# A change to a kernel

A Trainium2 kernel in Tile for eight cores. Each change is traced through the code before it is run; then its result is given, and at the end why.

## The kernel

This version passes the check below.

~~~python
import numpy as np
import ml_dtypes
import concourse.bass as bass
import concourse.tile as tile
from concourse import mybir
from concourse.libnrt import PhysicalAddress, get_dma_mask_from_physical, logical_to_physical_core_id
F32 = mybir.dt.float32
BF = mybir.dt.bfloat16
ALU = mybir.AluOpType
ACT = mybir.ActivationFunctionType
AX = mybir.AxisListType
NB = 4
NEG = -1.0e30
STAGGER = 14
def input_shard_spec():
    s = ("core_a", "core_b", "hbm")
    return {"x": (s, None, None), "ctx_4096": (s, None, None)}
def _dft_tables():
    l = np.arange(128)
    f, fi, h = np.arange(65), np.arange(1, 64), np.arange(64) + 0.5
    def c(ff):
        return np.cos(2 * np.pi * np.outer(ff, l) / 128)
    def s(ff):
        return -np.sin(2 * np.pi * np.outer(ff, l) / 128)
    def clamp(m):
        m = m.copy()
        m[:, 127] -= m.sum(1)
        return m
    w = np.full((65, 1), 2.0)
    w[0] = w[64] = 1.0
    g = np.vstack([w * c(f), 2 * s(fi)]) / 128
    go = 2 / 128 * np.vstack([c(h), s(h)])
    half = np.zeros((128, 128))
    half[127, :] = 0.5
    return [
        np.vstack([c(f), s(fi)]).T, np.vstack([s(f), c(fi)]).T,
        np.vstack([c(f), c(fi)]).T, np.vstack([s(f), -s(fi)]).T,
        clamp(np.vstack([c(h), c(h)])).T, clamp(np.vstack([s(h), -s(h)])).T,
        np.vstack([c(f), -s(fi)]).T, np.vstack([s(f), -c(fi)]).T,
        np.vstack([c(h), -s(h)]).T, np.vstack([s(h), -c(h)]).T,
        g, 0.5 * g, 0.5 * go, half, np.eye(128),
    ]
def _tables():
    dft = np.concatenate(_dft_tables(), axis=1)
    p = np.arange(128)
    h, t = p // 16, p % 16
    sel = np.zeros((128, 16, 128))
    for i in range(16):
        sel[:, i, :] = (t[:, None] == i) & (h[:, None] == p[None, :] // 16)
    key = np.arange(32)
    mask = np.where((key[None] >= t[:, None]) & (key[None] <= t[:, None] + 15), 0.0, NEG)
    hm = (h[:, None] == np.arange(8)[None]).astype(float)
    rest = np.concatenate([sel.reshape(128, -1), mask, hm], axis=1)
    return dft.astype(ml_dtypes.bfloat16), rest.astype(ml_dtypes.bfloat16)
def kernel(tc, ins, outs):
    nc = tc.nc
    out = outs[0]
    V, S, G, T = nc.vector, nc.scalar, nc.gpsimd, nc.tensor
    dft_np, rest_np = _tables()
    dft_d = nc.inline_tensor(dft_np, name="dft_tab")
    rest_d = nc.inline_tensor(rest_np, name="rest_tab")
    from contextlib import ExitStack
    es = ExitStack()
    with es:
        cst = es.enter_context(tc.tile_pool(name="cst", bufs=1))
        psA_pool = es.enter_context(tc.tile_pool(name="psA", bufs=3, space=bass.MemoryType.PSUM))
        psB_pool = es.enter_context(tc.tile_pool(name="psB", bufs=2, space=bass.MemoryType.PSUM))
        sm = es.enter_context(tc.tile_pool(name="sm", bufs=3))
        def psA():
            return psA_pool.tile([128, 1024], F32, name="psA", tag="psA")
        def psB():
            return psB_pool.tile([128, 512], F32, name="psB", tag="psB")
        def psBb():
            return psB_pool.tile([128, 1024], BF, name="psBb", tag="psB")
        xs, cs = [], []
        dft = cst.tile([128, 15 * 128], BF, name="dft")
        rest = cst.tile([128, 16 * 128 + 40], BF, name="rest")
        for b in range(NB):
            xb = cst.tile([128, 1024], BF, name=f"x{b}")
            cb = cst.tile([128, 1040], BF, name=f"c{b}")
            xs.append(xb)
            cs.append(cb)
        nc.sync.dma_start(out=xs[0][:], in_=ins["x"][0])
        nc.scalar.dma_start(out=dft[:], in_=dft_d[:])
        nc.sync.dma_start(out=cs[0][:, 8:1032], in_=ins["ctx_4096"][0])
        for b in range(1, NB):
            nc.sync.dma_start(out=xs[b][:], in_=ins["x"][b])
            nc.sync.dma_start(out=cs[b][:, 8:1032], in_=ins["ctx_4096"][b])
        for b in range(NB):
            G.memset(cs[b][:, 0:8], 0.0)
            G.memset(cs[b][:, 1032:1040], 0.0)
        MA, MC, MB, MD, MBo, MDo, ME, MF, MEo, MFo, MG, MGe, MGo, MH, ID = [
            dft[:, i * 128:(i + 1) * 128] for i in range(15)]
        NS = 2
        kps = [cst.tile([128, 1040], BF, name=f"kp{i}") for i in range(NS)]
        ptbd = [cst.tile([128, 16, 4, 128], BF, name=f"ptbd{i}") for i in range(NS)]
        vz = [cst.tile([128, 16, 8, 32], BF, name=f"vz{i}") for i in range(NS)]
        for i in range(NS):
            G.memset(ptbd[i][:], 0.0)
            G.memset(vz[i][:], 0.0)
            G.memset(kps[i][:, 0:8], 0.0)
            G.memset(kps[i][:, 1032:1040], 0.0)
        recv = [nc.dram_tensor(f"recv_buf{b}", [8, 128, 1024], BF) for b in range(NB)]
        bqko = cst.tile([128, 3], BF, name="bqko")
        brow = cst.tile([1, 1024], BF, name="brow")
        bvraw = cst.tile([1, 128], BF, name="bvraw")
        ones = cst.tile([1, 128], BF, name="ones")
        onec = cst.tile([128, 1], BF, name="onec")
        V.memset(onec[:], 1.0)
        mhalf = cst.tile([128, 1], F32, name="mhalf")
        V.memset(mhalf[:], -0.5)
        A0T = cst.tile([128, 8, 136], BF, name="A0T")
        WbT = cst.tile([128, 8, 1024], BF, name="WbT")
        B0T = cst.tile([128, 1024], BF, name="B0T")
        A1T = cst.tile([128, 8, 68], BF, name="A1T")
        B1T = cst.tile([64, 1024], BF, name="B1T")
        wT = cst.tile([128, 4, 128], BF, name="wT")
        bia = cst.tile([128, 3], F32, name="bia")
        vedge = cst.tile([1, 2, 4, 32], BF, name="vedge")
        hmf = cst.tile([128, 8], F32, name="hmf")
        wk = es.enter_context(tc.tile_pool(name="wk", bufs=2))
        w1 = es.enter_context(tc.tile_pool(name="w1", bufs=1))
        A0raw = wk.tile([128, 1024], BF, name="A0raw", tag="q")
        A1raw = wk.tile([64, 1024], BF, name="A1raw", tag="q")
        W0raw = wk.tile([8, 1024], BF, name="W0raw", tag="P")
        W1raw = wk.tile([4, 1024], BF, name="W1raw", tag="P")
        B0raw = wk.tile([128, 8, 8, 16], BF, name="B0raw", tag="rex")
        B1raw = wk.tile([128, 8, 4, 16], BF, name="B1raw", tag="rex")
        wqkvo = wk.tile([128, 4, 128], BF, name="wqkvo", tag="o")
        Wbraw = w1.tile([128, 8, 1024], BF, name="Wbraw", tag="qb")
        nc.scalar.dma_start(out=A0raw[:], in_=ins["L0_ffn_A_stack"].rearrange("e r d -> (e r) d"))
        nc.scalar.dma_start(out=W0raw[:], in_=ins["L0_ffn_W_router"][:, :])
        nc.scalar.dma_start(out=Wbraw[:], in_=ins["L0_ffn_W_base"].rearrange("(n p) d -> p n d", p=128))
        nc.scalar.dma_start(out=brow[:], in_=ins["L0_ffn_b_base"].rearrange("(a d) -> a d", a=1))
        for e in range(8):
            nc.gpsimd.dma_start(out=B0raw[:, :, e, :], in_=ins["L0_ffn_B_stack"][e].rearrange("(n p) r -> p n r", p=128))
        nc.scalar.dma_start(out=rest[:], in_=rest_d[:])
        for i, n in enumerate(["q", "k", "v", "o"]):
            nc.scalar.dma_start(out=wqkvo[:, i, :], in_=ins["L1_xattn_W" + n][:, :])
        for i, n in enumerate(["q", "k", "o"]):
            nc.scalar.dma_start(out=bqko[:, i:i + 1], in_=ins["L1_xattn_b" + n].rearrange("(d a) -> d a", a=1))
        nc.scalar.dma_start(out=bvraw[:], in_=ins["L1_xattn_bv"].rearrange("(a d) -> a d", a=1))
        nc.scalar.dma_start(out=A1raw[:], in_=ins["L1_ffn_A"].rearrange("e r d -> (e r) d"))
        nc.scalar.dma_start(out=W1raw[:], in_=ins["L1_ffn_Wr"][:, :])
        for e in range(4):
            nc.gpsimd.dma_start(out=B1raw[:, :, e, :], in_=ins["L1_ffn_B"][e].rearrange("(n p) r -> p n r", p=128))
        def windows(t):
            a = t[:, 0:1024]
            return bass.AP(a.tensor, a.offset, [list(a.ap[0]), [16, 64], [1, 32]])
        V.memset(ones[:], 1.0)
        V.memset(vedge[:], 1.0)
        V.memset(vedge[:, 0, 0, 0:8], 0.0)
        V.memset(vedge[:, 1, 3, 24:32], 0.0)
        S.mul(bia[:, 0:1], bqko[:, 0:1], 0.25)
        S.copy(bia[:, 1:3], bqko[:, 1:3])
        sel = rest[:, 0:2048].rearrange("p (t c) -> p t c", t=16)
        mask = rest[:, 2048:2080]
        S.copy(hmf[:], rest[:, 2080:2088])
        def tr(ps, src, m):
            T.transpose(ps, src, ID[:m, :m])
        def weights():
            yield
            pst = psBb()
            for n in range(8):
                tr(pst[:, n * 128:(n + 1) * 128], A0raw[:, n * 128:(n + 1) * 128], 128)
            S.copy(A0T[:, :, 0:128], pst[:].rearrange("p (n c) -> p n c", n=8))
            yield
            pst = psBb()
            for n in range(8):
                tr(pst[:, n * 8:(n + 1) * 8], W0raw[:, n * 128:(n + 1) * 128], 8)
            S.copy(A0T[:, :, 128:136], pst[:, 0:64].rearrange("p (n c) -> p n c", n=8))
            for d in range(8):
                yield
                pst = psBb()
                for n in range(8):
                    tr(pst[:, n * 128:(n + 1) * 128], Wbraw[:, n, d * 128:(d + 1) * 128], 128)
                S.copy(WbT[:, d, :], pst[:])
            yield
            pst = psBb()
            for n in range(8):
                tr(pst[:, n * 128:(n + 1) * 128], B0raw[:, n, :, :].rearrange("p e r -> p (e r)"), 128)
            S.copy(B0T[:], pst[:])
            yield
            pst = psBb()
            for n in range(4):
                tr(pst[:, n * 128:(n + 1) * 128], wqkvo[:, n, :], 128)
            S.copy(wT[:], pst[:, 0:512].rearrange("p (n c) -> p n c", n=4))
            yield
            pst = psBb()
            for n in range(8):
                tr(pst[:, n * 64:(n + 1) * 64], A1raw[:, n * 128:(n + 1) * 128], 64)
            S.copy(A1T[:, :, 0:64], pst[:, 0:512].rearrange("p (n c) -> p n c", n=8))
            yield
            pst = psBb()
            for n in range(8):
                tr(pst[:, n * 4:(n + 1) * 4], W1raw[:, n * 128:(n + 1) * 128], 4)
            S.copy(A1T[:, :, 64:68], pst[:, 0:32].rearrange("p (n c) -> p n c", n=8))
            yield
            pst = psBb()
            for n in range(8):
                tr(pst[0:64, n * 128:(n + 1) * 128], B1raw[:, n, :, :].rearrange("p e r -> p (e r)"), 128)
            S.copy(B1T[:], pst[0:64, :])
        def mm2(ps, lhsT, rhs, start, stop):
            for j in range(2):
                T.matmul(ps[:, j * 512:(j + 1) * 512], lhsT, rhs[:, j * 512:(j + 1) * 512], start=start, stop=stop)
        def layernorm(src, dst):
            st = sm.tile([128, 2, 6], F32, name="st")
            mv = sm.tile([128, 2], F32, name="mv")
            rs = sm.tile([128, 1], F32, name="rs")
            for j in range(2):
                V.bn_stats(out=st[:, j, :], in_=src[:, j * 512:(j + 1) * 512])
            V.bn_aggr(out=mv[:], in_=st[:])
            G.tensor_scalar(rs[:], mv[:, 1:2], 1e-5, None, ALU.add)
            G.tensor_tensor(rs[:], rs[:], mhalf[:], ALU.pow)
            V.tensor_scalar(dst, src, mv[:, 0:1], rs[:, 0:1], ALU.subtract, ALU.mult)
        def l0_attn(b):
            x, c = xs[b], cs[b][:, 8:1032]
            xn = wk.tile([128, 1024], BF, name="xn")
            layernorm(x[:], xn[:])
            yield
            sp = []
            for m in (MB, MD, MBo, MDo):
                p = psA()
                mm2(p, m, c, True, True)
                t = wk.tile([128, 1024], BF, name=f"sp{len(sp)}")
                S.copy(t[:], p[:])
                sp.append(t)
                yield
            Bt, Dt, Bo, Do = sp
            pr = []
            for m, t in ((MA, Bt), (MC, Dt)):
                p = psA()
                mm2(p, m, xn, True, True)
                q = wk.tile([128, 1024], BF, name=f"pr{len(pr)}", tag=f"pw{len(pr)}")
                V.tensor_tensor(q[:], p[:], t[:], ALU.mult)
                pr.append(q)
                yield
            cor = psA()
            for k in range(8):
                sl = slice(k * 128, (k + 1) * 128)
                T.matmul(cor[:, sl], pr[0][:, sl], MG, start=True, stop=False)
                T.matmul(cor[:, sl], pr[1][:, sl], MG, start=False, stop=True)
            top = sm.tile([128, 8, 8], F32, name="top")
            cr = wk.tile([128, 8, 128], F32, name="cr", bufs=1)
            v9 = sm.tile([128, 8], F32, name="v9")
            nv1 = sm.tile([128, 8], F32, name="nv1")
            ssum = sm.tile([128, 8], F32, name="ssum")
            rsum = sm.tile([128, 8], F32, name="rsum")
            e = wk.tile([128, 8, 128], F32, name="e", bufs=1)
            w = wk.tile([128, 8, 128], BF, name="w")
            for k in range(8):
                V.max(out=top[:, k, :], in_=cor[:, k * 128:(k + 1) * 128])
            V.tensor_scalar(nv1[:], top[:, :, 0], -1.0, None, ALU.mult)
            yield
            for k in range(8):
                S.activation(e[:, k, :], cor[:, k * 128:(k + 1) * 128], ACT.Exp, bias=nv1[:, k:k + 1])
                V.match_replace(out=cr[:, k, :], in_to_replace=top[:, k, :], in_values=cor[:, k * 128:(k + 1) * 128], imm_value=-3.0e38)
            yield
            V.tensor_reduce(v9[:], cr[:], AX.X, ALU.max)
            for k in range(8):
                V.scalar_tensor_tensor(w[:, k, :], cor[:, k * 128:(k + 1) * 128], v9[:, k:k + 1], e[:, k, :], ALU.is_ge, ALU.mult, accum_out=ssum[:, k:k + 1])
            V.reciprocal(rsum[:], ssum[:])
            yield
            for k in range(8):
                V.tensor_scalar(w[:, k, :], w[:, k, :], rsum[:, k:k + 1], None, ALU.mult)
            pt = psBb()
            for k in range(8):
                tr(pt[:, k * 128:(k + 1) * 128], w[:, k, :], 128)
            wt = wk.tile([128, 1024], BF, name="wt", tag="w")
            S.copy(wt[:], pt[:])
            yield
            prs = []
            for m, t in ((ME, Bt), (MF, Dt), (MEo, Bo), (MFo, Do)):
                p = psA()
                mm2(p, m, wt, True, True)
                q = wk.tile([128, 1024], BF, name=f"pw{len(prs)}")
                V.tensor_tensor(q[:], p[:], t[:], ALU.mult)
                prs.append(q)
                yield
            p = psA()
            mm2(p, ID, x, True, False)
            mm2(p, MH, c, False, False)
            for i, m in enumerate((MGe, MGe, MGo, MGo)):
                mm2(p, m, prs[i], False, i == 3)
            S.copy(x[:], p[:])
            yield
        def transpose_x(xn):
            pt = psBb()
            for k in range(8):
                tr(pt[:, k * 128:(k + 1) * 128], xn[:, k * 128:(k + 1) * 128], 128)
            xT = wk.tile([128, 8, 128], BF, name="xT")
            S.copy(xT[:], pt[:].rearrange("p (n c) -> p n c", n=8))
            return xT
        def moe_gate(hl, E, scale):
            nh = E * 16
            lg = sm.tile([128, 8], F32, name="lg")
            if E < 8:
                V.memset(lg[:], NEG)
            V.tensor_copy(lg[:, 0:E], hl[:, nh:nh + E])
            t8 = sm.tile([128, 8], F32, name="t8")
            V.max(out=t8[:], in_=lg[:])
            nm = sm.tile([128, 1], F32, name="nm")
            V.tensor_scalar(nm[:], t8[:, 0:1], -1.0, None, ALU.mult)
            ex = sm.tile([128, 8], F32, name="ex")
            S.activation(ex[:], lg[:], ACT.Exp, bias=nm[:, 0:1])
            g = sm.tile([128, 8], F32, name="g")
            gs = sm.tile([128, 1], F32, name="gs")
            V.scalar_tensor_tensor(g[:], lg[:], t8[:, 1:2], ex[:], ALU.is_ge, ALU.mult, accum_out=gs[:])
            gr = sm.tile([128, 1], F32, name="gr")
            V.reciprocal(gr[:], gs[:])
            V.tensor_scalar(g[:], g[:], gr[:, 0:1], scale, ALU.mult, ALU.mult)
            h = sm.tile([128, E, 16], BF, name=f"h{E}")
            V.tensor_tensor(h[:], hl[:, 0:nh].rearrange("p (e r) -> p e r", e=E), g[:, 0:E].unsqueeze(2).broadcast_to([128, E, 16]), ALU.mult)
            pt = psBb()
            tr(pt[0:nh, 0:128], h[:].rearrange("p e r -> p (e r)"), 128)
            hT = sm.tile([nh, 128], BF, name=f"hT{E}")
            V.tensor_copy(hT[:], pt[0:nh, 0:128])
            return hT
        def l0_ffn(b, x1):
            xn = wk.tile([128, 1024], BF, name="xn")
            layernorm(x1[:], xn[:])
            yield
            xT = transpose_x(xn)
            yield
            hl = psB()
            for k in range(8):
                T.matmul(hl[:, 0:136], xT[:, k, :], A0T[:, k, :], start=(k == 0), stop=(k == 7))
            hT = moe_gate(hl, 8, 2.0)
            yield
            p = psA()
            for k in range(8):
                mm2(p, xT[:, k, :], WbT[:, k, :], k == 0, False)
            mm2(p, ID, x1, False, False)
            mm2(p, ones[:], brow, False, False)
            mm2(p, hT[:], B0T, False, True)
            S.copy(x1[:], p[:])
            yield
        def l1_attn(b, x2):
            cpad = cs[b]
            vzb, ptb = vz[b % NS], ptbd[b % NS]
            kp = kps[b % NS]
            p = psA()
            mm2(p, wT[:, 1, :], cpad[:, 8:1032], True, True)
            S.activation(kp[:, 8:1032], p[:], ACT.Identity, bias=bia[:, 1:2])
            cw = w1.tile([128, 64, 32], BF, name="cw")
            G.tensor_copy(cw[:], windows(cpad))
            yield
            for g in range(4):
                pv = psB()
                for i in range(4):
                    tl = g * 4 + i
                    o = pv[:, i * 128:(i + 1) * 128]
                    lh = cw[:, tl * 4:tl * 4 + 4, :].rearrange("p n k -> p (n k)")
                    lv = ones[:] if 0 < tl < 15 else vedge[:, tl // 15].rearrange("p n k -> p (n k)")
                    T.matmul(o, lh, wT[:, 2, :], start=True, stop=False)
                    T.matmul(o, lv, bvraw[:], start=False, stop=True)
                pvr = pv[:].rearrange("p (i h two d) -> p i h two d", i=4, two=2, d=16)
                for par in range(2):
                    S.copy(vzb[:, g * 4:(g + 1) * 4, par::2, par * 16:par * 16 + 16], pvr[:, :, :, par, :])
                yield
            xn = wk.tile([128, 1024], BF, name="xn")
            layernorm(x2[:], xn[:])
            yield
            p = psA()
            mm2(p, wT[:, 0, :], xn, True, True)
            q = wk.tile([128, 1024], BF, name="q")
            S.activation(q[:], p[:], ACT.Identity, bias=bia[:, 0:1], scale=0.25)
            qb = w1.tile([128, 64, 8, 16], BF, name="qb")
            for h in range(8):
                (V if h < 5 else G).tensor_scalar(qb[:, :, h, :], q[:].rearrange("p (n t) -> p n t", t=16), hmf[:, h:h + 1], None, ALU.mult)
            yield
            nm = sm.tile([128, 64], BF, name="nmx")
            P = wk.tile([128, 64, 32], BF, name="P")
            for hf in range(2):
                p = psA()
                for j in range(2):
                    for n in range(16):
                        bl = hf * 32 + j * 16 + n
                        T.matmul(p[:, j * 512 + n * 32:j * 512 + n * 32 + 32], qb[:, bl, :, :].rearrange("p h t -> p (h t)"), kp[:, bl * 16:bl * 16 + 32], start=(n == 0), stop=False, skip_group_check=True)
                    T.matmul(p[:, j * 512:(j + 1) * 512], ID, mask.unsqueeze(1).broadcast_to([128, 16, 32]), start=False, stop=False, skip_group_check=True)
                V.tensor_reduce(nm[:, hf * 32:hf * 32 + 32], p[:].rearrange("p (n k) -> p n k", k=32), AX.X, ALU.max, negate=True)
                for j in range(2):
                    o = hf * 32 + j * 16
                    T.matmul(p[:, j * 512:(j + 1) * 512], ID, nm[:, o:o + 16].unsqueeze(2).broadcast_to([128, 16, 32]), start=False, stop=True, skip_group_check=True)
                S.activation(P[:, hf * 32:hf * 32 + 32, :], p[:].rearrange("p (n k) -> p n k", k=32), ACT.Exp)
                yield
            for hf in range(2):
                pt = psBb()
                for i in range(8):
                    tl = hf * 8 + i
                    tr(pt[:, i * 128:(i + 1) * 128], P[:, tl * 4:tl * 4 + 4, :].rearrange("p n k -> p (n k)"), 128)
                for g in range(4):
                    src = pt[32 * g:32 * g + 32, :].rearrange("p (i c) -> p i c", i=8)
                    dst = ptb[32 * g:32 * g + 32, hf * 8:hf * 8 + 8, g, :]
                    if g % 2 == 0:
                        V.tensor_copy(dst, src)
                    else:
                        S.copy(dst, src)
                yield
            ss = sm.tile([128, 64], F32, name="ss")
            rsb = sm.tile([128, 64], BF, name="rsb")
            pss = psB()
            for bl in range(64):
                T.matmul(pss[:, bl:bl + 1], ptb[:, bl // 4, bl % 4, :], onec[:], start=True, stop=True)
            V.reciprocal(ss[:], pss[:, 0:64])
            G.tensor_copy(rsb[:], ss[:])
            yield
            pa = psA()
            for tl in range(16):
                for h in range(8):
                    T.matmul(pa[32 * (h // 2):32 * (h // 2) + 32, tl * 64:(tl + 1) * 64], vzb[:, tl, h, :], ptb[:, tl, :, h * 16:(h + 1) * 16],
                             start=(h % 2 == 0), stop=(h % 2 == 1), skip_group_check=True)
            pe = psA()
            for t in range(16):
                T.matmul(pe[:, t * 64:(t + 1) * 64], sel[:, t, :], rsb[:], start=True, stop=True)
            rex = wk.tile([128, 64, 16], BF, name="rex")
            S.copy(rex[:], pe[:].rearrange("p (t n) -> p n t", t=16))
            at = wk.tile([128, 1024], BF, name="at", tag="q")
            V.tensor_tensor(at[:], pa[:], rex[:].rearrange("p n t -> p (n t)"), ALU.mult)
            yield
            p = psA()
            mm2(p, wT[:, 3, :], at, True, False)
            mm2(p, ID, x2, False, True)
            S.activation(x2[:], p[:], ACT.Identity, bias=bia[:, 2:3])
            yield
        def l1_ffn(b, x3, os):
            xn = wk.tile([128, 1024], BF, name="xn")
            layernorm(x3[:], xn[:])
            yield
            xT = transpose_x(xn)
            yield
            hl = psB()
            for k in range(8):
                T.matmul(hl[:, 0:68], xT[:, k, :], A1T[:, k, :], start=(k == 0), stop=(k == 7))
            hT = moe_gate(hl, 4, 4.0)
            yield
            p = psA()
            mm2(p, ID, x3, True, False)
            mm2(p, hT[:], B1T, False, True)
            o = wk.tile([128, 1024], BF, name="o")
            S.copy(o[:], p[:])
            os[b] = o
            yield
        def route(arm, rank):
            src = arm.logical - arm.logical % 8 + rank
            me = logical_to_physical_core_id(src, arm.node_id_4, trn_type="TRN2")
            to = logical_to_physical_core_id(src - rank, arm.node_id_4, trn_type="TRN2")
            return PhysicalAddress.from_phys(to), get_dma_mask_from_physical(me, to)
        outv = out.rearrange("(r b) l d -> b r l d", b=NB)
        with tc.collective(replica_groups=[list(range(8))], shared_outs=[r[:] for r in recv], sems=NB) as cc:
            os = {}
            def batch(b):
                yield from l0_attn(b)
                yield from l0_ffn(b, xs[b])
                yield from l1_attn(b, xs[b])
                yield from l1_ffn(b, xs[b], os)
                if b < NB - 1:
                    inc = cc.remote_dma_broadcast_einops(recv[b][:], os[b][:], remote_sem=cc.sems[b], repeat="R p f -> S R p f")
                    cc.wait_inc(cc.sems[b], inc, acquire=[recv[b][:]])
                    nc.sync.dma_start(out=outv[b], in_=recv[b][:])
            wgen = weights()
            gens = [batch(b) for b in range(NB)]
            done = [False] * NB
            tick = 0
            while not all(done):
                for b in range(NB):
                    if tick >= STAGGER * b and not done[b]:
                        done[b] = next(gens[b], "end") == "end"
                for _ in range(2):
                    next(wgen, None)
                tick += 1
            o = os[NB - 1]
            b = NB - 1
            nc.sync.dma_start(out=out[b], in_=o[:])
            for arm in tc.SwitchCoreId([mybir.EngineType.Pool, mybir.EngineType.SP], n=256):
                rank = arm.logical % 8
                if rank == 0:
                    total = sum(bin(route(arm, r)[1]).count("1") for r in range(1, 8))
                    cc.wait_inc(cc.sems[b], total, acquire=[recv[b][:]])
                    nc.sync.dma_start(out=outv[b, 1:8], in_=recv[b][1:8])
                else:
                    dst, msk = route(arm, rank)
                    cc.remote_dma(recv[b][rank], o[:], remote_sem=cc.sems[b], pid=dst.pnc, routing_id=dst.rid, dma_engine_mask=msk)
~~~

## The check

Each version is built for the chip and then run in the instruction-level simulator with its race detector on. The run must end, and the outputs must be finite and agree with the reference within bounds. A version can fail by a data race, a semaphore race, a deadlock, NaN or inf, wrong values, a read of memory that it has not written, or a refusal by the build. The simulator fills memory that was never written with NaN and refuses most reads of bytes that still belong to an earlier tile. Tile gives a tile its slot at its first write; tiles of one tag take their slots in the order in which the code first writes them, while other ready work may be reordered; a deadlock over slots is found when the kernel is built.

## Change 1, to the kernel above

~~~diff
--- before.py
+++ after.py
@@ -45,12 +45,15 @@
     p = np.arange(128)
     h, t = p // 16, p % 16
     sel = np.zeros((128, 16, 128))
+    selb = np.zeros((128, 16, 128))
     for i in range(16):
         sel[:, i, :] = (t[:, None] == i) & (h[:, None] == p[None, :] // 16)
+        selb[:64, i, :] = np.arange(64)[:, None] == 4 * i + p[None, :] // 32
     key = np.arange(32)
     mask = np.where((key[None] >= t[:, None]) & (key[None] <= t[:, None] + 15), 0.0, NEG)
-    hm = (h[:, None] == np.arange(8)[None]).astype(float)
-    rest = np.concatenate([sel.reshape(128, -1), mask, hm], axis=1)
+    hm = ((h % 4)[:, None] == np.arange(4)[None]).astype(float)
+    og = (p[:, None] // 32 == np.arange(4)[None]).astype(float)
+    rest = np.concatenate([sel.reshape(128, -1), selb.reshape(128, -1), mask, np.tile(mask.T, (4, 1)), hm, og], axis=1)
     return dft.astype(ml_dtypes.bfloat16), rest.astype(ml_dtypes.bfloat16)
 def kernel(tc, ins, outs):
     nc = tc.nc
@@ -74,7 +77,7 @@
             return psB_pool.tile([128, 1024], BF, name="psBb", tag="psB")
         xs, cs = [], []
         dft = cst.tile([128, 15 * 128], BF, name="dft")
-        rest = cst.tile([128, 16 * 128 + 40], BF, name="rest")
+        rest = cst.tile([128, 4264], BF, name="rest")
         for b in range(NB):
             xb = cst.tile([128, 1024], BF, name=f"x{b}")
             cb = cst.tile([128, 1040], BF, name=f"c{b}")
@@ -96,8 +99,6 @@
         ptbd = [cst.tile([128, 16, 4, 128], BF, name=f"ptbd{i}") for i in range(NS)]
         vz = [cst.tile([128, 16, 8, 32], BF, name=f"vz{i}") for i in range(NS)]
         for i in range(NS):
-            G.memset(ptbd[i][:], 0.0)
-            G.memset(vz[i][:], 0.0)
             G.memset(kps[i][:, 0:8], 0.0)
             G.memset(kps[i][:, 1032:1040], 0.0)
         recv = [nc.dram_tensor(f"recv_buf{b}", [8, 128, 1024], BF) for b in range(NB)]
@@ -105,8 +106,6 @@
         brow = cst.tile([1, 1024], BF, name="brow")
         bvraw = cst.tile([1, 128], BF, name="bvraw")
         ones = cst.tile([1, 128], BF, name="ones")
-        onec = cst.tile([128, 1], BF, name="onec")
-        V.memset(onec[:], 1.0)
         mhalf = cst.tile([128, 1], F32, name="mhalf")
         V.memset(mhalf[:], -0.5)
         A0T = cst.tile([128, 8, 136], BF, name="A0T")
@@ -117,9 +116,8 @@
         wT = cst.tile([128, 4, 128], BF, name="wT")
         bia = cst.tile([128, 3], F32, name="bia")
         vedge = cst.tile([1, 2, 4, 32], BF, name="vedge")
-        hmf = cst.tile([128, 8], F32, name="hmf")
+        hmf = cst.tile([128, 4], F32, name="hmf")
         wk = es.enter_context(tc.tile_pool(name="wk", bufs=2))
-        w1 = es.enter_context(tc.tile_pool(name="w1", bufs=1))
         A0raw = wk.tile([128, 1024], BF, name="A0raw", tag="q")
         A1raw = wk.tile([64, 1024], BF, name="A1raw", tag="q")
         W0raw = wk.tile([8, 1024], BF, name="W0raw", tag="P")
@@ -127,13 +125,13 @@
         B0raw = wk.tile([128, 8, 8, 16], BF, name="B0raw", tag="rex")
         B1raw = wk.tile([128, 8, 4, 16], BF, name="B1raw", tag="rex")
         wqkvo = wk.tile([128, 4, 128], BF, name="wqkvo", tag="o")
-        Wbraw = w1.tile([128, 8, 1024], BF, name="Wbraw", tag="qb")
+        Wbraw = ptbd[1][:].rearrange("p a b c -> p (a b c)").rearrange("p (n d) -> p n d", n=8)
         nc.scalar.dma_start(out=A0raw[:], in_=ins["L0_ffn_A_stack"].rearrange("e r d -> (e r) d"))
         nc.scalar.dma_start(out=W0raw[:], in_=ins["L0_ffn_W_router"][:, :])
-        nc.scalar.dma_start(out=Wbraw[:], in_=ins["L0_ffn_W_base"].rearrange("(n p) d -> p n d", p=128))
+        nc.scalar.dma_start(out=Wbraw, in_=ins["L0_ffn_W_base"].rearrange("(n p) d -> p n d", p=128))
         nc.scalar.dma_start(out=brow[:], in_=ins["L0_ffn_b_base"].rearrange("(a d) -> a d", a=1))
         for e in range(8):
-            nc.gpsimd.dma_start(out=B0raw[:, :, e, :], in_=ins["L0_ffn_B_stack"][e].rearrange("(n p) r -> p n r", p=128))
+            nc.sync.dma_start(out=B0raw[:, :, e, :], in_=ins["L0_ffn_B_stack"][e].rearrange("(n p) r -> p n r", p=128))
         nc.scalar.dma_start(out=rest[:], in_=rest_d[:])
         for i, n in enumerate(["q", "k", "v", "o"]):
             nc.scalar.dma_start(out=wqkvo[:, i, :], in_=ins["L1_xattn_W" + n][:, :])
@@ -143,7 +141,7 @@
         nc.scalar.dma_start(out=A1raw[:], in_=ins["L1_ffn_A"].rearrange("e r d -> (e r) d"))
         nc.scalar.dma_start(out=W1raw[:], in_=ins["L1_ffn_Wr"][:, :])
         for e in range(4):
-            nc.gpsimd.dma_start(out=B1raw[:, :, e, :], in_=ins["L1_ffn_B"][e].rearrange("(n p) r -> p n r", p=128))
+            nc.sync.dma_start(out=B1raw[:, :, e, :], in_=ins["L1_ffn_B"][e].rearrange("(n p) r -> p n r", p=128))
         def windows(t):
             a = t[:, 0:1024]
             return bass.AP(a.tensor, a.offset, [list(a.ap[0]), [16, 64], [1, 32]])
@@ -154,8 +152,11 @@
         S.mul(bia[:, 0:1], bqko[:, 0:1], 0.25)
         S.copy(bia[:, 1:3], bqko[:, 1:3])
         sel = rest[:, 0:2048].rearrange("p (t c) -> p t c", t=16)
-        mask = rest[:, 2048:2080]
-        S.copy(hmf[:], rest[:, 2080:2088])
+        selb = rest[0:64, 2048:4096].rearrange("p (t c) -> p t c", t=16)
+        mask = rest[:, 4096:4128]
+        maskT = rest[:, 4128:4256]
+        og = rest[:, 4260:4264]
+        S.copy(hmf[:], rest[:, 4256:4260])
         def tr(ps, src, m):
             T.transpose(ps, src, ID[:m, :m])
         def weights():
@@ -180,6 +181,13 @@
             for n in range(8):
                 tr(pst[:, n * 128:(n + 1) * 128], B0raw[:, n, :, :].rearrange("p e r -> p (e r)"), 128)
             S.copy(B0T[:], pst[:])
+            for i in range(NS):
+                for j in range(4):
+                    yield
+                    G.memset(ptbd[i][:, :, j, :], 0.0)
+                for j in range(2):
+                    yield
+                    G.memset(vz[i][:, j * 8:j * 8 + 8], 0.0)
             yield
             pst = psBb()
             for n in range(4):
@@ -261,8 +269,7 @@
                 V.scalar_tensor_tensor(w[:, k, :], cor[:, k * 128:(k + 1) * 128], v9[:, k:k + 1], e[:, k, :], ALU.is_ge, ALU.mult, accum_out=ssum[:, k:k + 1])
             V.reciprocal(rsum[:], ssum[:])
             yield
-            for k in range(8):
-                V.tensor_scalar(w[:, k, :], w[:, k, :], rsum[:, k:k + 1], None, ALU.mult)
+            G.tensor_tensor(w[:], w[:], rsum[:].unsqueeze(2).broadcast_to([128, 8, 128]), ALU.mult)
             pt = psBb()
             for k in range(8):
                 tr(pt[:, k * 128:(k + 1) * 128], w[:, k, :], 128)
@@ -293,24 +300,25 @@
             return xT
         def moe_gate(hl, E, scale):
             nh = E * 16
-            lg = sm.tile([128, 8], F32, name="lg")
+            hs = sm.tile([128, nh + 8], F32, name=f"hs{E}")
             if E < 8:
-                V.memset(lg[:], NEG)
-            V.tensor_copy(lg[:, 0:E], hl[:, nh:nh + E])
+                G.memset(hs[:, nh + E:nh + 8], NEG)
+            S.copy(hs[:, 0:nh + E], hl[:, 0:nh + E])
+            lg = hs[:, nh:nh + 8]
             t8 = sm.tile([128, 8], F32, name="t8")
-            V.max(out=t8[:], in_=lg[:])
+            V.max(out=t8[:], in_=lg)
             nm = sm.tile([128, 1], F32, name="nm")
             V.tensor_scalar(nm[:], t8[:, 0:1], -1.0, None, ALU.mult)
             ex = sm.tile([128, 8], F32, name="ex")
-            S.activation(ex[:], lg[:], ACT.Exp, bias=nm[:, 0:1])
+            S.activation(ex[:], lg, ACT.Exp, bias=nm[:, 0:1])
             g = sm.tile([128, 8], F32, name="g")
             gs = sm.tile([128, 1], F32, name="gs")
-            V.scalar_tensor_tensor(g[:], lg[:], t8[:, 1:2], ex[:], ALU.is_ge, ALU.mult, accum_out=gs[:])
+            V.scalar_tensor_tensor(g[:], lg, t8[:, 1:2], ex[:], ALU.is_ge, ALU.mult, accum_out=gs[:])
             gr = sm.tile([128, 1], F32, name="gr")
             V.reciprocal(gr[:], gs[:])
             V.tensor_scalar(g[:], g[:], gr[:, 0:1], scale, ALU.mult, ALU.mult)
             h = sm.tile([128, E, 16], BF, name=f"h{E}")
-            V.tensor_tensor(h[:], hl[:, 0:nh].rearrange("p (e r) -> p e r", e=E), g[:, 0:E].unsqueeze(2).broadcast_to([128, E, 16]), ALU.mult)
+            V.tensor_tensor(h[:], hs[:, 0:nh].rearrange("p (e r) -> p e r", e=E), g[:, 0:E].unsqueeze(2).broadcast_to([128, E, 16]), ALU.mult)
             pt = psBb()
             tr(pt[0:nh, 0:128], h[:].rearrange("p e r -> p (e r)"), 128)
             hT = sm.tile([nh, 128], BF, name=f"hT{E}")
@@ -342,21 +350,21 @@
             p = psA()
             mm2(p, wT[:, 1, :], cpad[:, 8:1032], True, True)
             S.activation(kp[:, 8:1032], p[:], ACT.Identity, bias=bia[:, 1:2])
-            cw = w1.tile([128, 64, 32], BF, name="cw")
+            cw = wk.tile([128, 64, 32], BF, name="cw", tag="P")
             G.tensor_copy(cw[:], windows(cpad))
             yield
-            for g in range(4):
-                pv = psB()
-                for i in range(4):
-                    tl = g * 4 + i
+            for g in range(2):
+                pv = psA()
+                for i in range(8):
+                    tl = g * 8 + i
                     o = pv[:, i * 128:(i + 1) * 128]
                     lh = cw[:, tl * 4:tl * 4 + 4, :].rearrange("p n k -> p (n k)")
                     lv = ones[:] if 0 < tl < 15 else vedge[:, tl // 15].rearrange("p n k -> p (n k)")
                     T.matmul(o, lh, wT[:, 2, :], start=True, stop=False)
                     T.matmul(o, lv, bvraw[:], start=False, stop=True)
-                pvr = pv[:].rearrange("p (i h two d) -> p i h two d", i=4, two=2, d=16)
+                pvr = pv[:].rearrange("p (i h two d) -> p i h two d", i=8, two=2, d=16)
                 for par in range(2):
-                    S.copy(vzb[:, g * 4:(g + 1) * 4, par::2, par * 16:par * 16 + 16], pvr[:, :, :, par, :])
+                    S.copy(vzb[:, g * 8:(g + 1) * 8, par::2, par * 16:par * 16 + 16], pvr[:, :, :, par, :])
                 yield
             xn = wk.tile([128, 1024], BF, name="xn")
             layernorm(x2[:], xn[:])
@@ -365,56 +373,65 @@
             mm2(p, wT[:, 0, :], xn, True, True)
             q = wk.tile([128, 1024], BF, name="q")
             S.activation(q[:], p[:], ACT.Identity, bias=bia[:, 0:1], scale=0.25)
-            qb = w1.tile([128, 64, 8, 16], BF, name="qb")
-            for h in range(8):
-                (V if h < 5 else G).tensor_scalar(qb[:, :, h, :], q[:].rearrange("p (n t) -> p n t", t=16), hmf[:, h:h + 1], None, ALU.mult)
-            yield
+            qb = wk.tile([128, 64, 4, 16], BF, name="qb")
+            for h in range(4):
+                V.tensor_scalar(qb[:, :, h, :], q[:].rearrange("p (n t) -> p n t", t=16), hmf[:, h:h + 1], None, ALU.mult)
+            yield
+            def qkblock(bl, hh):
+                r = slice(64 * hh, 64 * hh + 64)
+                return qb[r, bl, :, :].rearrange("p h t -> p (h t)"), kp[r, bl * 16:bl * 16 + 32]
             nm = sm.tile([128, 64], BF, name="nmx")
-            P = wk.tile([128, 64, 32], BF, name="P")
             for hf in range(2):
                 p = psA()
                 for j in range(2):
+                    T.matmul(p[:, j * 512:(j + 1) * 512], ID, mask.unsqueeze(1).broadcast_to([128, 16, 32]), start=True, stop=False, skip_group_check=True)
                     for n in range(16):
-                        bl = hf * 32 + j * 16 + n
-                        T.matmul(p[:, j * 512 + n * 32:j * 512 + n * 32 + 32], qb[:, bl, :, :].rearrange("p h t -> p (h t)"), kp[:, bl * 16:bl * 16 + 32], start=(n == 0), stop=False, skip_group_check=True)
-                    T.matmul(p[:, j * 512:(j + 1) * 512], ID, mask.unsqueeze(1).broadcast_to([128, 16, 32]), start=False, stop=False, skip_group_check=True)
+                        for hh in range(2):
+                            qq, kk = qkblock(hf * 32 + j * 16 + n, hh)
+                            T.matmul(p[64 * hh:64 * hh + 64, j * 512 + n * 32:j * 512 + n * 32 + 32], qq, kk, start=False, stop=(n == 15), skip_group_check=True)
                 V.tensor_reduce(nm[:, hf * 32:hf * 32 + 32], p[:].rearrange("p (n k) -> p n k", k=32), AX.X, ALU.max, negate=True)
+                yield
+            pt = psBb()
+            tr(pt[0:64, 0:128], nm[:], 128)
+            nmT = sm.tile([64, 128], BF, name="nmT")
+            V.tensor_copy(nmT[:], pt[0:64, 0:128])
+            P = wk.tile([128, 16, 128], BF, name="P")
+            for hf in range(2):
+                p = psA()
                 for j in range(2):
-                    o = hf * 32 + j * 16
-                    T.matmul(p[:, j * 512:(j + 1) * 512], ID, nm[:, o:o + 16].unsqueeze(2).broadcast_to([128, 16, 32]), start=False, stop=True, skip_group_check=True)
-                S.activation(P[:, hf * 32:hf * 32 + 32, :], p[:].rearrange("p (n k) -> p n k", k=32), ACT.Exp)
-                yield
-            for hf in range(2):
-                pt = psBb()
-                for i in range(8):
-                    tl = hf * 8 + i
-                    tr(pt[:, i * 128:(i + 1) * 128], P[:, tl * 4:tl * 4 + 4, :].rearrange("p n k -> p (n k)"), 128)
-                for g in range(4):
-                    src = pt[32 * g:32 * g + 32, :].rearrange("p (i c) -> p i c", i=8)
-                    dst = ptb[32 * g:32 * g + 32, hf * 8:hf * 8 + 8, g, :]
-                    if g % 2 == 0:
-                        V.tensor_copy(dst, src)
-                    else:
-                        S.copy(dst, src)
-                yield
+                    o = p[:, j * 512:(j + 1) * 512]
+                    T.matmul(o, ID, maskT.unsqueeze(1).broadcast_to([128, 4, 128]), start=True, stop=False, skip_group_check=True)
+                    for i in range(4):
+                        tl = hf * 8 + j * 4 + i
+                        T.matmul(o[:, i * 128:(i + 1) * 128], selb[:, tl, :], nmT[:], start=False, stop=False, skip_group_check=True)
+                        for g in range(4):
+                            for hh in range(2):
+                                qq, kk = qkblock(tl * 4 + g, hh)
+                                T.matmul(o[32 * g:32 * g + 32, i * 128 + 64 * hh:i * 128 + 64 * hh + 64], kk, qq, start=False, stop=(i == 3), skip_group_check=True)
+                S.activation(P[:, hf * 8:hf * 8 + 8, :], p[:].rearrange("p (n k) -> p n k", k=128), ACT.Exp)
+                yield
+            for g in range(4):
+                r = slice(32 * g, 32 * g + 32)
+                (V if g < 2 else G).tensor_copy(ptb[r, :, g, :], P[r, :, :])
             ss = sm.tile([128, 64], F32, name="ss")
             rsb = sm.tile([128, 64], BF, name="rsb")
             pss = psB()
-            for bl in range(64):
-                T.matmul(pss[:, bl:bl + 1], ptb[:, bl // 4, bl % 4, :], onec[:], start=True, stop=True)
+            for tl in range(16):
+                T.matmul(pss[:, tl * 4:tl * 4 + 4], P[:, tl, :], og, start=True, stop=True)
             V.reciprocal(ss[:], pss[:, 0:64])
             G.tensor_copy(rsb[:], ss[:])
+            yield
+            pe = psA()
+            for t in range(16):
+                T.matmul(pe[:, t * 64:(t + 1) * 64], sel[:, t, :], rsb[:], start=True, stop=True)
+            rex = wk.tile([128, 64, 16], BF, name="rex")
+            S.copy(rex[:], pe[:].rearrange("p (t n) -> p n t", t=16))
             yield
             pa = psA()
             for tl in range(16):
                 for h in range(8):
                     T.matmul(pa[32 * (h // 2):32 * (h // 2) + 32, tl * 64:(tl + 1) * 64], vzb[:, tl, h, :], ptb[:, tl, :, h * 16:(h + 1) * 16],
                              start=(h % 2 == 0), stop=(h % 2 == 1), skip_group_check=True)
-            pe = psA()
-            for t in range(16):
-                T.matmul(pe[:, t * 64:(t + 1) * 64], sel[:, t, :], rsb[:], start=True, stop=True)
-            rex = wk.tile([128, 64, 16], BF, name="rex")
-            S.copy(rex[:], pe[:].rearrange("p (t n) -> p n t", t=16))
             at = wk.tile([128, 1024], BF, name="at", tag="q")
             V.tensor_tensor(at[:], pa[:], rex[:].rearrange("p n t -> p (n t)"), ALU.mult)
             yield
~~~

### Trace

1. The diff, hunk by hunk.
- `_tables`: adds `selb`, makes `hm` four columns, adds `og` and a tiled `mask.T`. `rest` becomes 4264 columns.
- Setup: the early memsets of `ptbd` and `vz` go, as do `onec` and pool `w1`. `hmf` becomes [128,4].
- `Wbraw` becomes a view of `ptbd[1]`. The B-stack DMAs move from gpsimd to sync.
- `weights()`: 12 new yields with memsets of `ptbd` and `vz`.
- `l0_attn`: eight V multiplies become one G `tensor_tensor`.
- `moe_gate`: PSUM is copied once to `hs`.
- `l1_attn`: `cw` shares tag "P"; V projections use psA; `qb` is halved with two slots. Scores use 64-row contractions, and a second pass computes transposed scores directly. Sums come from `P` with `og`, and `pe` precedes `pa`.

2. Table columns: 2048 + 2048 + 32 + 128 + 4 + 4 = 4264. The slices are 0:2048, 2048:4096, 4096:4128, 4128:4256, 4256:4260 and 4260:4264. `mask.T` is [32,128], and tiling by (4,1) gives [128,128]. All match.

3. Is `Wbraw` read after the new memset destroys it? `ptbd[1]` holds 16*4*128 = 8192 elements, which is 8*1024. The eight `Wbraw` transposes are written in `weights()` before `G.memset(ptbd[i][:, :, j, :], 0.0)`. Both use the same tile, so Tile orders the memset after the reads. `weights()` has 11 + 12 + 4 = 27 sections, two per tick, so it ends in tick 13. `l0_attn` takes 16 ticks and `l0_ffn` four, so batch 0 first writes `vz[0]` in tick 21 and `ptbd[0]` in tick 29. Four j values cover ptbd and two halves of eight cover vz. Closed.

4. Do the moved DMAs need a cast? The destinations are BF, and the neighbouring A, W and x loads into BF tiles already run on sync or scalar. The Trainium skill limits casts to SWDGE, so those inputs must be BF. The dtype of the B stacks is not printed separately, and nothing suggests a difference. One DMA has 128*8 = 1024 short runs, below 65,535 per engine.

5. Can tag "P" block? Its order is W0raw, W1raw, cw0, P0, cw1, P1. W1raw is last read in `weights()`, by tick 13. cw0 is written at tick 20 and last read at tick 22. P0 is written at 27 and last read at 29. cw1 comes at tick 34. Each predecessor by two has its last reader earlier in code order, so no slot cycle forms. W0raw and W1raw fit within 4096 bytes per partition. PSUM stays at 3*2 + 2 = 8 banks.

6. SBUF total, as the change adds a few KiB. The large cst tiles are dft 3840, rest 8528, x 8192, c 8320, kp 4160, ptbd 32768, vz 16384, brow/bvraw/ones 2560, A0T 2176, WbT 16384, B0T 2048, A1T 1088, B1T 2048, wT 1024 and vedge 512. Their sum is 110032, and the tiny tiles add about 128. wk holds q, rex, o, xn, w and xT at 2048 each, P 4096, sp 8192, pw 8192 and qb 8192. That is 40960, twice 81920, plus `cr` and `e` 8192, giving 90112. sm is about 3048*3 = 9144, plus about 456 of padding. The total is near 209872 bytes against about 208 KiB. It fits by about 3 KiB.

7. `G.tensor_tensor(w[:], w[:], rsum...)`: all operands are SBUF, the broadcast is [128,8,128], and `rsum` is written by V before it. `moe_gate`: for E=4 the G memset fills columns 68:72 of `hs`, and S fills 0:68. For E=8, S fills 0:136. `V.max` then reads only written bytes. Both hold.

8. First score pass. `hmf[p,h]` is 1 where (p//16)%4 == h. For `hh`=1, rows 64:128 contract `qb` [64,64] with `kp` [64,32] into `p[64:128]`. Output row 64+16h+t is head 4+h, as before. The mask matmul with `start=True` covers all 512 columns and clears the whole bank. Later matmuls use `start=False` and add. The values are right.

9. Are the row tiles of the first pass a bank hazard? `hh`=0 starts at SBUF partition 0 and writes PSUM partitions 0-63. `hh`=1 starts at 64 and writes 64-127. The quadrants differ, and the collision measured in the Trainium skill's PSUM page concerns one bank and one quadrant. The vendor sentence quoted there is stricter and forbids different row tiles in one bank at once. This place is doubtful, not decided.

10. Second pass values. `selb[:, tl, :]` [64,128] against `nmT` [64,128] gives out[p,c] = nm[c, 4tl+p//32]. For tl=0, g=0 the score matmul writes keys into 0:32 and columns 0:64 or 64:128. For tl=15, g=3 the block is 63, reading `kp[:, 1008:1040]`, inside the tile. `maskT` is indexed [key, query]. `nmT` comes from a [128,64] transpose into `pt[0:64, 0:128]`, fully written. The sum over `og` gives one column per block. The algebra equals the old one.

11. Does anything keep the row tiles of the second pass apart? The lines are:
`qq, kk = qkblock(tl * 4 + g, hh)` and
`T.matmul(o[32 * g:32 * g + 32, i * 128 + 64 * hh:...], kk, qq, start=False, ...)`.
For hf=0, j=0, i=0, g=0: `hh`=0 has operands on partitions 0-63 and writes PSUM 0:32, columns 0:64 of the first bank. The next instruction, `hh`=1, has operands on 64-127 and writes the same PSUM 0:32, columns 64:128, in the same bank. The row tiles are 0 and 64 in one tiling mode, with one bank and one quadrant.

12. Could engine order close it? Matmuls start and complete in order, but the TensorE page of the Trainium skill says different row groups run concurrently, starting about 4 ns apart. The PSUM page says two TensorE writes from different row tiles of one tiling mode into one bank and quadrant raise `PSUM_COLLISION` at 4 or more fp32 columns. Here each has 64. Tile gives two TensorE instructions queue order only, and that does not suffice across row tiles. Both halves use one psA tile, and no wait stands between them. The case repeats at g=3 (96:128) and at tl=15. The old code contracted all 128 partitions, so it had one row tile. The suspicion stays open as a failure.

13. Remaining places. `pv` uses 8*128 = 1024 columns, two banks; each 128-column group starts and finishes before the next. The `G` copies of `P` into `ptb[64:128]` stay in SBUF and on the same partitions. `pe` reads `rsb` after G writes it. `pa` reads `ptb` diagonals over zeroed off-diagonals. These hold.

14. Weighing. Values, space, slots and initialisation close. The fault met first is the unsynchronised pair of row tiles writing one bank and quadrant in the transposed-score loop, on every batch. Step 9 is a weaker form of it. The residual doubt is whether the checker models concurrent row tiles. The expected result is a PSUM bank conflict.

Verdict before the run: it fails with a data race (chance of passing: 37 in 100).

### Result

The version failed with a data race.

~~~text
concourse.bass_interp.WorkerRaceCondition: Worker process crashed during simulation: 1 (exit code 1), 2 (exit code 1), 3 (exit code 1), 4 (exit code 1), 5 (exit code 1), 6 (exit code 1), 7 (exit code 1), 8 (exit code 1)
Worker 1 raised bass_rust.PsumBankConflict: PSUM bank conflict (core 0): PE WRITE(psA_911) and the earlier PE WRITE(psA_911) both use PSUM bank 0, partitions 0-31, and nothing orders them: the earlier instruction is PE instruction #852 and engine PE is only synchronized with PE instructions through #842. PSUM collision: two Tensor Engine matmuls from different row tiles (stationary operands at SBUF partitions 0 and 64, tiling mode 64x32) write the same PSUM bank quadrant (partitions 0-31 and 0-31) without ordering. The PE array runs different row tiles of one tiling mode concurrently; on trn2  [cut]
Prior Instruction I-914 :  PE Matmult out=[dt.float32@psA_911_set:[[1024, 32], [1, 64]]] in=[dt.bfloat16@qb_742_set:[[4096, 64], [1, 64]], dt.bfloat16@kp0_133_set:[[1040, 64], [1, 32]]] start_tensor_calc=False stop_tensor_calc=False tile_size=(64, 32) tile_position=(0, 0) ldweights=False  layer=timed_kernel
Current Instruction I-915 :  PE Matmult out=[dt.float32@psA_911_set+64:[[1024, 32], [1, 64]]] in=[dt.bfloat16@qb_742_set+262144:[[4096, 64], [1, 64]], dt.bfloat16@kp0_133_set+66560:[[1040, 64], [1, 32]]] start_tensor_calc=False stop_tensor_calc=False tile_size=(64, 32) tile_position=(64, 0) ldweights=False  layer=timed_kernel
Prior Instruction Traceback:
File "kernel.py", line 485, in kernel
done[b] = next(gens[b], "end") == "end"
File "kernel.py", line 472, in batch
yield from l1_attn(b, xs[b])
File "kernel.py", line 410, in l1_attn
T.matmul(o[32 * g:32 * g + 32, i * 128 + 64 * hh:i * 128 + 64 * hh + 64], kk, qq, start=False, stop=(i == 3), skip_group_check
~~~

## Trying a fix

Step 11 found this fault: I-914 (`hh`=0, tile_position (0, 0)) and I-915 (`hh`=1, tile_position (64, 0)) both write `psA_911` bank 0, partitions 0-31, 64 columns apart, in mode 64x32. Each half needs its own bank; the first pass already separates its halves by quadrant.

~~~diff
--- before.py
+++ after.py
@@ -401,13 +401,12 @@
                 for j in range(2):
                     o = p[:, j * 512:(j + 1) * 512]
-                    T.matmul(o, ID, maskT.unsqueeze(1).broadcast_to([128, 4, 128]), start=True, stop=False, skip_group_check=True)
-                    for i in range(4):
-                        tl = hf * 8 + j * 4 + i
-                        T.matmul(o[:, i * 128:(i + 1) * 128], selb[:, tl, :], nmT[:], start=False, stop=False, skip_group_check=True)
+                    T.matmul(o, ID, maskT[:, j * 64:(j + 1) * 64].unsqueeze(1).broadcast_to([128, 8, 64]), start=True, stop=False, skip_group_check=True)
+                    for i in range(8):
+                        tl = hf * 8 + i
+                        T.matmul(o[:, i * 64:(i + 1) * 64], selb[:, tl, :], nmT[:, j * 64:(j + 1) * 64], start=False, stop=False, skip_group_check=True)
                         for g in range(4):
-                            for hh in range(2):
-                                qq, kk = qkblock(tl * 4 + g, hh)
-                                T.matmul(o[32 * g:32 * g + 32, i * 128 + 64 * hh:i * 128 + 64 * hh + 64], kk, qq, start=False, stop=(i == 3), skip_group_check=True)
-                S.activation(P[:, hf * 8:hf * 8 + 8, :], p[:].rearrange("p (n k) -> p n k", k=128), ACT.Exp)
+                            qq, kk = qkblock(tl * 4 + g, j)
+                            T.matmul(o[32 * g:32 * g + 32, i * 64:(i + 1) * 64], kk, qq, start=False, stop=(i == 7), skip_group_check=True)
+                    S.activation(P[:, hf * 8:hf * 8 + 8, j * 64:(j + 1) * 64], o.rearrange("p (n k) -> p n k", k=64), ACT.Exp)
                 yield
             for g in range(4):
~~~

In mode 64x32, row tile 0 now writes only the first bank and row tile 64 only the second. Eight blocks of 64 columns fill each 512-column bank, and the two activations restore the old layout of `P`. Space and slots are unchanged. The remaining risks are the 64-row `selb` matmul before row tile 64 in one bank, though its mode differs, and the Pool copies into `ptb`, which the first run never reached. Chance of passing: 66 in 100.

The patched version passed the check.

The run confirms that one bank per half satisfies the check; the patched version was not run on a chip. The patch cures the fault and adds no wait between the row tiles. It issues one half after the other, and it uses two activations per score tile. Under the vendor's stricter sentence from step 9, the first score pass would be another place to mend, and so would the 64-row `selb` matmul that shares the second bank with row tile 64. The check accepts that pair, whose tiling modes differ.

## Why change 1 failed

The rule is in the PSUM page of the Trainium skill: two TensorE writes from different row tiles of one tiling mode need ordering between them when they share a bank and quadrant, and queue order does not supply it. Before the change each score matmul contracted all 128 partitions, so only one row tile existed. A chip would be harmed too: that page reports error 1004 at four or more fp32 columns.

The trace in hindsight. The forecast was right; steps 11 and 12 decided it.

Step 3 miscounts at "The eight `Wbraw` transposes": there are eight sections of eight `tr` calls each, so 64. All of them are still written before the memsets, so the conclusion stands. Its 27 sections hold: the yields are one, one, eight, one, twelve, then four, and one section of work follows each. The generator needs 28 resumes, and two per tick end in tick 13.

Step 9's doubt about the first pass, halves on partitions 0-63 and 64-127, is settled for the checker: the patched version keeps that pass and passes. On the chip the vendor's sentence, which forbids different row tiles in one bank at once, leaves it open. The patched version keeps the same tiles and pools, so it also bears out that the space of step 6 fits and that the slots of step 5 do not deadlock; it does not confirm the exact byte sum.

To carry over. When a contraction is split over SBUF rows, list for each pair of matmuls with no wait or explicit drain between them the tiling mode, the operands' start partition and the output's bank and quadrant: different row tiles of one tiling mode must not share both bank and quadrant without a wait or an explicit drain.
